# A change to a kernel

A Trainium2 kernel in raw Bass. Each change is traced through the code before it is run; then its result is given, and at the end why.

## The inputs

From the reference program:

~~~python
kernel_name = 'mk_conv_attn_hybrid_d2_conv_nhwc512_r4_eaf68a'
~~~

The reference program's inputs, by name, type and shape:

~~~text
x: float32 [16, 16, 16, 128]
L0_conv_w_qkv: float32 [1536, 128]
L0_conv_pos_embedding: float32 [15, 15]
L0_conv_w_out: float32 [128, 512]
L0_conv_b_out: float32 [128]
L1_attn_w_qkv: float32 [128, 384]
L1_attn_b_qkv: float32 [384]
L1_attn_w_out: float32 [128, 128]
L1_attn_b_out: float32 [128]
L1_ffn_router_w: float32 [8, 128]
L1_ffn_router_b: float32 [8]
L1_ffn_fc1_w: float32 [8, 512, 128]
L1_ffn_fc1_b: float32 [8, 512]
L1_ffn_fc2_w: float32 [8, 128, 256]
L1_ffn_fc2_b: float32 [8, 128]
~~~

## The kernel

This version passes the check below. Parts that the changes do not touch are left out, as marked.

~~~python
import numpy as np
import concourse.bass as bass
from concourse import mybir
from contextlib import ExitStack
B, C = 16, 128
TOK = 256
NTOK = B * TOK
H0, D0 = 16, 32
NCH = H0 * D0 // 128
WIN = 64
NWIN = TOK // WIN
H1, D1 = 8, 16
PAD1 = 32
QK1 = 2 * C
PIECES = 3
HROWS = PIECES * D1
MROW = 2 * HROWS
NPAIR = H1 // 2
W1COLS = 3 * C
E, HID, TOPK = 8, 256, 2
NFC = E * HID // 128
TS = 256
NS = TS // 128
REGION = NTOK
NULL_ROW = E * REGION
NT = (TOPK * NTOK - E) // TS + E
ROW = C + 2
WT = 4 * 128 + 2 * C + 5
STG = 4
XB = 6
YB = 3
GRP = 512
NGRP = NTOK // GRP
MAXT = NTOK // TS
AU, BU = 4, 8
GU = 10
QUAD = 4
ST_LAG = 5
PTBUFS = 8
TB = 4
RBUFS = 4
GATHER_AWAKE = 32
SCALE0 = D0 ** -0.5
SCALE1 = C ** -0.5
EPS = 1e-5
C0_DMAS, C1_DMAS, F_DMAS = (2 + NCH) * 16, 13 * 16, 16
GN_FIRST = B // 4
class Image:
    def __init__(self, j, half, par):
        self.j, self.half, self.par = j, half, par
    def cols(self, width):
        return slice(self.j * width, (self.j + 1) * width)
def wait(eng, sem, value):
    if value <= 0:
        return
    eng.wait_ge(sem, value)
def chunk_use(n):
    return n + n // NCH
def value_use(pr):
    return (NCH + 1) * pr + NCH
def turned_head(J, prev, n):
    k = n - ST_LAG
    if k >= 0:
        return [] if J is None else [(J, k)]
    return [] if prev is None else [(prev, k + BU)]
def maxima(J, prev, n):
    if n == QUAD:
        return [] if J is None else [(J, 0)]
    return [(prev, 1)] if n == 0 and prev is not None else []
def four_heads(J, n):
    return [(J, {3: 0, 5: QUAD}[n])] if J is not None and n in (3, 5) else []
def turned(J, prev, n):
    if n % 2:
        return []
    u = n // 2 - 1
    return [(x, u % AU) for x in ((J if u >= 0 else prev),) if x is not None]
def applied(J, prev, n):
    return turned(J, prev, n - 1) if n % 2 else []
def values_made(G, A, n):
    if n % NCH:
        return []
    return [(x, (n // NCH - 1) % 2) for x in ((G if n else A),) if x is not None]
def hybrid_kernel(nc, x_tok, x_ch, w0, wo0, bo0, pos, mask, ident_d, gmat_d, sel_d, iota_d,
                  w1, bq1, bk1, bv1, wo1, bo1, rw, rb, f1, f1b, f2, f2b, out):
    f32, f32r, u32 = mybir.dt.float32, mybir.dt.float32r, mybir.dt.uint32
    ALU, ACT, AX = mybir.AluOpType, mybir.ActivationFunctionType, mybir.AxisListType
    ctx = ExitStack()
    with ctx:
        def sb(name, shape, dt=f32):
            return ctx.enter_context(nc.sbuf_tensor(name, shape, dt))
        def sem(name):
            return ctx.enter_context(nc.semaphore(name))
        def sem2(name):
            return [sem(f"{name}{p}") for p in range(2)]
        ident = sb("ident", [128, 128])
# ... lines 96 to 100 left out
        half = sb("half", [128, B])
# ... lines 102 to 104 left out
        bo1s = sb("bo1s", [128, 2, C])
# ... lines 106 to 114 left out
        step_n = sb("step_n", [128, MAXT])
        upto = sb("upto", [128, E, E])
        tile_n = sb("tile_n", [128, NT])
        row_n = sb("row_n", [128, NS])
        spare = sb("spare", [128, NT, NS])
        ones = sb("ones", [128, 128])
        later = sb("later", [128, 128])
        laterf = sb("laterf", [128, 128], mybir.dt.int32)
        ebase = sb("ebase", [128, E])
        tokid = sb("tokid", [128, 2 * B, 2], u32)
        tn2 = sb("tn2", [128, 2, 2, C])
        rec = sb("rec", [128, RBUFS, 2, 2, ROW])
        lg = sb("lg", [128, 2, E])
        mx8 = sb("mx8", [128, 2, 8])
        ix8 = sb("ix8", [128, 2, 8], u32)
        rdel = sb("rdel", [128, 2, 1])
        rexp = sb("rexp", [128, 2, 1])
        rden = sb("rden", [128, 2, 1])
        chose = sb("chose", [128, 2, 2, E])
        both = sb("both", [128, 2, 2, E])
        ahead = sb("ahead", [128, 2, E])
        place = sb("place", [128, 2, E])
        mine = sb("mine", [128, 2, 2, E])
        slotf = sb("slotf", [128, 2, 2])
        slot = sb("slot", [128, RBUFS, 2, 2], u32)
        ot1 = sb("ot1", [128, 2, TOK])
        on1 = sb("on1", [128, 2, H1, D1])
        rco = sb("rco", [128, 2, H1])
        o1 = sb("o1", [128, TOK])
        t1b = sb("t1b", [128, TB, 2, C])
        t2 = sb("t2", [128, 2, C])
        st2, mv2, rs2 = sb("st2", [128, 2, 6]), sb("mv2", [128, 2, 2]), sb("rs2", [128, 2])
        with ExitStack() as first:
            def sf(name, shape):
                return first.enter_context(nc.sbuf_tensor(name, shape, f32))
# ... lines 150 to 156 left out
        def sa_(name, shape, dt=f32):
            return attention.enter_context(nc.sbuf_tensor(name, shape, dt))
# ... lines 159 to 169 left out
        st1, mv1, rs1, tn1 = sa_("st1", [128, 2, 6]), sa_("mv1", [128, 2, 2]), sa_("rs1", [128, 2]), sa_("tn1", [128, 2, C])
# ... lines 171 to 176 left out
        t1 = sa_("t1", [128, 2, C])
# ... lines 178 to 183 left out
        v1 = sa_("v1", [128, 2, 2, H1, PAD1])
        pa = sa_("pa", [128, AU, 8, WIN])
        mxa = sa_("mxa", [128, 2, 8])
        sma = sa_("sma", [128, 2, 8])
        rca = sa_("rca", [128, 2, 8])
        pta = sa_("pta", [128, 2, 512])
        mxb = sa_("mxb", [128, 2, 2, H1])
        ptb = sa_("ptb", [128, PTBUFS, 2, TOK])
        attention.close()
        ws = sb("ws", [128, STG, WT])
        xt2 = sb("xt2", [128, XB, NS, ROW])
        xs = sb("xs", [C, 2, TS])
        sil = sb("sil", [128, 2, 2, TS])
# ... lines 197 to 221 left out
        slots = nc.dram_tensor("slots", (NULL_ROW + TS, ROW), f32).ap()
        ysl = nc.dram_tensor("ysl", (TOPK * NTOK + NT * TS, C), f32).ap()
        def bank(name):
            return ctx.enter_context(nc.psum_tensor(name, [128, 512], f32))
        pG, pM, pSA, pSB, pTB, pOB = (bank(n) for n in ("pG", "pM", "pSA", "pSB", "pTB", "pOB"))
        pTO = ctx.enter_context(nc.psum_tensor("pTO", [128, 2, 512], f32))
# ... lines 228 to 243 left out
        sa_mm, sa_add, sa_max, sa_sub, sa_exp, sa_sum, sa_rcp, sa_nrm = (
            sem(n) for n in ("sa_mm", "sa_add", "sa_max", "sa_sub", "sa_exp", "sa_sum", "sa_rcp", "sa_nrm"))
        ta_mm, ta_ev, oa_mm, oa_ev = (sem(n) for n in ("ta_mm", "ta_ev", "oa_mm", "oa_ev"))
        sb_mm, sb_max, mt_mm, mt_ev, st_mm, st_exp = (
            sem(n) for n in ("sb_mm", "sb_max", "mt_mm", "mt_ev", "st_mm", "st_exp"))
# ... lines 249 to 252 left out
        m_xb, m_o, m_t, m_st, m_ag, m_eps, m_pow, m_tn, m_T, m_hi, m_lo, m_klo, m_q, m_qhi, m_qlo = (
            sem(n) for n in ("m_xb", "m_o", "m_t", "m_st", "m_ag", "m_eps", "m_pow", "m_tn", "m_T", "m_hi", "m_lo",
                             "m_klo", "m_q", "m_qhi", "m_qlo"))
        m_v, m_vev, m_tb = (sem(n) for n in ("m_v", "m_vev", "m_tb"))
        r_o, r_t, r_st, r_ag, r_eps, r_pow, r_tn, r_T, r_f, r_lg, r_lgev, r_two = (
            sem(n) for n in ("r_o", "r_t", "r_st", "r_ag", "r_eps", "r_pow", "r_tn", "r_T", "r_f",
                             "r_lg", "r_lgev", "r_two"))
# ... lines 260 to 264 left out
        z_pool, z_later = sem("z_pool"), sem("z_later")
# ... lines 266 to 283 left out
        LAGS = (2, 1, 0, -1, -2, -3, -4, -5, -6)
        def peeled(i):
            return [Image(i + lag, (i + lag) // 2, (i + lag) % 2) if 0 <= i + lag < B else None for lag in LAGS]
        def pipeline(iteration, after=None):
            for i in range(-2, B + 6):
                iteration(*peeled(i))
                if after is not None:
                    after(i)
        def rows_landed(eng):
            for b in range(YB):
                eng.wait_ge(y_dma[b], 16 * NS * ((NT - 1 - b) // YB + 1))
        def projection(J, use):
            return pM if J.j < 2 and use % 2 else pG
        def projection_read(J, use):
            return J.j * GU + use - (1 if J.j < 2 else 0)
        GN_PARTS = (range(0, GN_FIRST), range(GN_FIRST, B))
# ... lines 300 to 365 left out
            def after(i):
                if i == B:
                    sp.wait_ge(sa_mm, B * AU)
                    sp.wait_ge(oa_mm, B * AU)
                    sp.dma_start(fw[:, :, 0:4 * 128], f1.rearrange("p (e k) -> p e k", e=E)).then_inc(d_fw, 16)
                    sp.dma_start(fw[:, :, 4 * 128:4 * 128 + 2 * C], f2.rearrange("p (e k) -> p e k", e=E)).then_inc(d_fw, 16)
                    sp.dma_start(fw[:, :, WT - 5:WT - 1], f1b.rearrange("p (e k) -> p e k", e=E)).then_inc(d_fw, 16)
                    sp.dma_start(fw[:, :, WT - 1], f2b.rearrange("e c -> c e"), allow_slow_non_contiguous=True)\
                      .then_inc(d_fw, 16)
# ... lines 375 to 393 left out
                sp.dma_start(out_v[g], yc[:, 0, g, :].rearrange("p (s c) -> p s c", c=C)).then_inc(o_dma, 16)
            sp.wait_ge(o_dma, 16 * NGRP)
        @block.gpsimd
        def _(pool):
            pool.memset(half[:, :], -0.5).then_inc(z_half, 1)
            pool.wait_ge(z_half, 1)
            pool.memset(ones[:, :], 1.0).then_inc(z_pool, 1)
            def group_roots(part):
                t = slice(GN_PARTS[part].start, GN_PARTS[part].stop)
                pool.wait_ge(gn_eps, part + 1)
                pool.tensor_tensor(grs[:, t], gsq[:, t], half[:, t], ALU.pow).then_inc(gn_pow, 1)
                pool.wait_ge(gn_pow, part + 1)
            group_roots(0)
            def image(j):
                return Image(j, j // 2, j % 2)
            def departures(K, n):
# ... lines 410 to 420 left out
                return [(image(K.j - 1), sk) for sk in before] + [(K, sk) for sk in at_once]
            def depart(K, n):
                for J, (s, k) in departures(K, n):
                    if (s, k) == (0, 0):
                        scatter_ready(J)
                    scatter(J, s, k)
            def scatter_ready(J):
                pool.wait_ge(r_two, J.j + 1)
                pool.wait_ge(z_slot[J.par], J.half * 16 + 16)
                pool.wait_ge(q_w2, J.j + 1)
                pool.wait_ge(q_slot, J.j + 1)
            def scatter(J, s, k):
                pool.indirect_dma_start(
                    slots, bass.IndirectOffsetOnAxis(ap=slot[:, J.j % RBUFS, k, s:s + 1], axis=0),
                    rec[:, J.j % RBUFS, s, k, :], None).then_inc(slot_dma[J.j % RBUFS], 16)
            def iteration(X, G, A, M, Bm, T, R, L, K):
                if X is not None and X.j == GN_FIRST:
                    group_roots(1)
                if X is not None and X.j == 1:
                    pool.memset(ahead[:, :, :], 0.0)
                    pool.memset(both[:, :, :, :], 0.0).then_inc(z_pool, 1)
                    pool.iota(laterf[:, :], [[1, 128]], base=0, channel_multiplier=-1).then_inc(z_pool, 1)
                    pool.iota(tokid[:, :, :].rearrange("p (g s) k -> p g s k", s=4), [[GRP, NGRP], [1, 4], [NTOK, 2]], base=0,
                              channel_multiplier=4).then_inc(z_pool, 1)
                    pool.iota(ebase[:, :], [[REGION, E]], base=0, channel_multiplier=0,
                              allow_small_or_imprecise_dtypes=True).then_inc(z_pool, 1)
                    pool.iota(step_n[:, :], [[TS, MAXT]], base=0, channel_multiplier=0, allow_small_or_imprecise_dtypes=True)
                    pool.iota(tile_n[:, :], [[1, NT]], base=0, channel_multiplier=0, allow_small_or_imprecise_dtypes=True)
# ... lines 449 to 451 left out
                    pool.iota(upto[:, :, :], [[1, E], [-1, E]], base=0, channel_multiplier=0,
                              allow_small_or_imprecise_dtypes=True).then_inc(z_pool, 1)
                if X is not None and X.j in (2, 3):
                    pool.memset(kbd1[X.par][:, :, :, :].bitcast(f32), 0.0).then_inc(z_k1, 1)
                    own_row = kbd1[X.par].rearrange("p (g c) a k -> p g (c a) k", g=2).bitcast(f32)
                    pool.wait_ge(z_k1, 2 * QUAD * X.par + 1)
                    for r in range(QUAD):
                        pool.memset(own_row[MROW:MROW + r + 1, :, r, :], 1.0).then_inc(z_k1, 1)
                    for r in range(1, QUAD):
                        pool.wait_ge(z_k1, 2 * QUAD * X.par + r + 2)
                        pool.memset(own_row[MROW:MROW + r, :, r, :], 0.0).then_inc(z_k1, 1)
                    pool.wait_ge(z_k1, 2 * QUAD * (X.par + 1))
                if X is not None and X.j == 3:
                    pool.memset(v1[:, :, :, :, D1:], 1.0).then_inc(z_pool, 1)
                for n in range(8):
                    if n == 0 and M is not None:
                        if M.j == 0:
                            pool.wait_ge(d_c0, C0_DMAS)
                        pool.wait_ge(xt_dma[M.par], M.half * 16 + 16)
                        pool.tensor_tensor(xt[:, M.par, :, :], xt[:, M.par, :, :], bo0s[:, :, :],
                                           ALU.add).then_inc(m_xb, 1)
                    if n == 4 and M is not None:
                        pool.wait_ge(m_eps, M.j + 1)
                        pool.tensor_tensor(rs1[:, :], rs1[:, :], half[:, 0:2], ALU.pow).then_inc(m_pow, 1)
                    if n == 5 and M is not None:
                        pool.wait_ge(m_t, M.j + 1)
                        wait(pool, r_t, M.j - TB + 1)
                        pool.tensor_tensor(t1b[:, M.j % TB, :, :], t1[:, :, :], bo1s[:, :, :], ALU.add).then_inc(m_tb, 1)
                    if n == 3 and R is not None:
                        pool.wait_ge(r_eps, R.j + 1)
                        pool.tensor_tensor(rs2[:, :], rs2[:, :], half[:, 0:2], ALU.pow).then_inc(r_pow, 1)
                    if n == 3 and K is not None:
                        pool.wait_ge(q_place, K.j + 1)
                        wait(pool, q_fin, K.j * 3)
                        pool.tensor_tensor(mine[:, :, :, :], chose[:, :, :, :],
                                           place[:, :, :].unsqueeze(1).to_broadcast([128, 2, 2, E]), ALU.mult).then_inc(q_mine, 1)
                    if n == 6 and L is not None:
                        pool.wait_ge(q_top, L.j * 3 + 3)
                        wait(pool, q_a1, L.j)
                        wait(pool, q_pos, L.j - 1)
                        pool.tensor_tensor(both[:, L.par, :, :], chose[:, 0, :, :], chose[:, 1, :, :], ALU.add).then_inc(q_both, 1)
                    if n == 3:
                        depart(K, n)
                    if n == 7 and L is not None:
                        if L.j == 0:
                            pool.wait_ge(z_pool, 4)
                        pool.wait_ge(r_tn, L.j + 1)
                        wait(pool, slot_dma[L.j % RBUFS], L.j // RBUFS * 64)
                    if A is not None and n % 2 == 0:
                        u = n // 2
                        pool.wait_ge(sa_max, A.j * AU + (u + 1))
                        pool.tensor_tensor(pa[:, u, :, :], pa[:, u, :, :],
                                           mxa[:, u % 2, :].unsqueeze(2).to_broadcast([128, 8, WIN]),
                                           ALU.subtract).then_inc(sa_sub, 1)
                    if A is not None and n % 2 == 1:
                        u = n // 2
# ... lines 508 to 524 left out
                    if n == 7 and L is not None:
                        for k in range(2):
                            pool.tensor_copy(rec[:, L.j % RBUFS, :, k, 0:C], tn2[:, L.par, :, :])
                        pool.tensor_copy(rec[:, L.j % RBUFS, :, :, C + 1].bitcast(u32),
                                         tokid[:, L.j * 2:L.j * 2 + 2, :])\
                            .then_inc(r_two, 1)
                    if n != 3:
                        depart(K, n)
            pipeline(iteration)
            for t in range(NT):
                pool.wait_ge(e_dst, 2 * t + 2)
                pool.wait_ge(y_w, t + 1)
                for n in range(NS):
                    pool.indirect_dma_start(ysl, bass.IndirectOffsetOnAxis(ap=dst[:, t % YB, n:n + 1], axis=0),
# ... lines 539 to 543 left out
        def _(a):
# ... lines 545 to 550 left out
            a.activation(wvh[:, :], wvs, ACT.Copy).then_inc(c_act, 1)
            def iteration(X, G, A, M, Bm, T, R, L, K):
                def keys_or_queries(n):
                    a.wait_ge(g_mm, G.j * GU + (chunk_use(n) + 1))
                    if n < NCH:
                        wait(a, sa_mm, (G.j - 1) * AU)
                        a.activation(k0[:, G.par, n, :], projection(G, chunk_use(n))[:, 0:TOK], ACT.Copy).then_inc(g_ev, 1)
                    else:
                        wait(a, sa_mm, (G.j - 1) * AU)
                        if G.j < 2:
                            a.wait_ge(c_dve, (WVL, W1L)[G.j])
                        a.activation(q0[:, G.par, n - NCH, :], projection(G, chunk_use(n))[:, 0:TOK], ACT.Copy,
                                     scale=SCALE0).then_inc(g_ev, 1)
                for n in range(8):
                    if Bm is not None and n == 0:
                        a.wait_ge(m_v, Bm.j + 1)
                        wait(a, ob_mm, (Bm.j - 1) * BU)
                        a.activation(v1[:, Bm.par, :, :, 0:D1], pM[:, 0:TOK].rearrange("p (a h d) -> p a h d", a=2, d=D1),
# ... lines 569 to 641 left out
            def after(i):
                if i == -1:
                    a.wait_ge(d_c1, C1_DMAS)
                    a.activation(w1s[:, 0:C], w1s[:, 0:C], ACT.Copy, scale=SCALE1).then_inc(c_act, 1)
                    a.wait_ge(c_act, W1S)
                    a.activation(w1h[:, :], w1s, ACT.Copy).then_inc(c_act, 1)
                    a.activation(bq1x[:, :], bq1s[:, :], ACT.Copy, scale=SCALE1).then_inc(c_act, 1)
# ... lines 649 to 654 left out
            def weights(t):
                if t >= STG:
                    a.wait_ge(y_ev, t - STG + 1)
                e = a.value_load(t_exp[0:1, t:t + 1], min_val=0, max_val=E - 1)
                a.activation(ws[:, t % STG, :], fw[:, bass.ds(e, 1), :].rearrange("p a k -> p (a k)"), ACT.Copy)\
                 .then_inc(e_w, 1)
            def gate(t):
                a.wait_ge(e_w, t + 1)
                a.wait_ge(e_h1, t + 1)
                wait(a, e_gat, t - 1)
                for c in range(2):
                    last = a.activation(sil[:, t % 2, c, :], (pSA, pSB)[t % 2][:, c * TS:(c + 1) * TS], ACT.Silu,
                                        bias=ws[:, t % STG, WT - 5 + c:WT - 4 + c])
                last.then_inc(e_sil, 1)
            def evict(t):
                a.wait_ge(e_y, t + 1)
                wait(a, y_T, t - 1)
                a.activation(yt[:, t % 2, :], (pOB, pOA)[t % 2][:, 0:TS], ACT.Identity,
                             bias=ws[:, t % STG, WT - 1:WT]).then_inc(y_ev, 1)
# ... lines 674 to 686 left out
        def _(v):
# ... lines 688 to 702 left out
            def group_variance(images, part):
                t = slice(images.start, images.stop)
                v.wait_ge(gn_mm, part)
                v.tensor_copy(gsum[:, t, :], pOB[:, 2 * t.start:2 * t.stop].rearrange("p (b t) -> p b t", t=2))\
                 .then_inc(gn_cp, 1)
                v.wait_ge(gn_cp, part)
                v.tensor_tensor(gsq[:, t], gsum[:, t, 0], gsum[:, t, 0], ALU.mult).then_inc(gn_own, 1)
                v.wait_ge(gn_own, 5 * part - 1)
                v.tensor_tensor(gsq[:, t], gsum[:, t, 1], gsq[:, t], ALU.subtract).then_inc(gn_own, 1)
                v.wait_ge(gn_own, 5 * part)
                v.tensor_scalar(gsq[:, t], gsq[:, t], EPS, None, ALU.add).then_inc(gn_eps, 1)
# ... lines 714 to 728 left out
            def iteration(X, G, A, M, Bm, T, R, L, K):
                for n in range(8):
# ... lines 731 to 771 left out
                    if K is not None and n == 4:
                        v.wait_ge(q_mine, K.j + 1)
                        v.tensor_reduce(slotf[:, :, :], mine[:, :, :, :], AX.X, ALU.add).then_inc(q_fin, 1)
                    if K is not None and n == 5:
                        v.wait_ge(q_fin, K.j * 3 + 3)
                        wait(v, slot_dma[K.j % RBUFS], K.j // RBUFS * 64)
                        v.tensor_copy(slot[:, K.j % RBUFS, :, :], slotf[:, :, :]).then_inc(q_slot, 1)
                    if M is not None and n == 3:
                        v.wait_ge(m_o, M.j + 1)
                        v.wait_ge(m_xb, M.j + 1)
                        wait(v, m_tb, M.j)
                        v.tensor_tensor(t1[:, :, :], pM[:, 0:TOK].rearrange("p (s c) -> p s c", s=2),
                                        xt[:, M.par, :, :], ALU.add).then_inc(m_t, 1)
                        v.wait_ge(m_t, M.j + 1)
                        for s in range(2):
                            last = v.bn_stats(st1[:, s, :], t1[:, s, :])
                        last.then_inc(m_st, 1)
                    if R is not None and n == 2:
                        v.wait_ge(r_o, R.j + 1)
                        v.wait_ge(m_tb, R.j + 1)
                        wait(v, res_dma, R.j * 16)
                        v.tensor_tensor(t2[:, :, :], pOB[:, 0:TOK].rearrange("p (s c) -> p s c", s=2),
                                        t1b[:, R.j % TB, :, :], ALU.add).then_inc(r_t, 1)
                    if T is not None and n == 7:
                        heads = pOB[:, :].rearrange("p (s h e) -> p s h e", s=2, e=PAD1)
                        v.wait_ge(ot_mm, T.j + 1)
                        v.reciprocal(rco[:, :, :], heads[:, :, :, D1]).then_inc(ot_rcp, 1)
                        wait(v, on_mm, T.j)
                        v.wait_ge(ot_rcp, T.j + 1)
                        v.tensor_tensor(on1[:, :, :, :], heads[:, :, :, 0:D1],
                                        rco[:, :, :].unsqueeze(3).to_broadcast([128, 2, H1, D1]), ALU.mult).then_inc(ot_nrm, 1)
                    if M is not None and n == 6:
                        v.wait_ge(m_qhi, M.j + 1)
                        v.scalar_tensor_tensor(kst1[:, 1, :], pM[:, 0:TOK], bk1s[:, 0:1], kst1[:, 0, :].bitcast(f32),
                                               ALU.add, ALU.subtract).then_inc(m_klo, 1)
                        v.scalar_tensor_tensor(qst1[:, 2, :], pM[:, TOK:2 * TOK], bq1x[:, 0:1], qst1[:, 0, :].bitcast(f32),
                                               ALU.add, ALU.subtract).then_inc(m_qlo, 1)
                    if M is not None and n == 3:
                        v.wait_ge(m_st, M.j + 1)
                    if Bm is not None:
                        bank = (pSB, pSA)[n % 2]
                        v.wait_ge(sb_mm, Bm.j * BU + (n + 1))
                        v.tensor_reduce(mxb[:, Bm.par, n % 2, n // 2 * 2:n // 2 * 2 + 2], bank[:, :].rearrange("p (a k) -> p a k", a=2), AX.X,
                                        ALU.max, negate=True).then_inc(sb_max, 1)
                    if M is not None and n == 3:
                        for s in range(2):
                            last = v.bn_aggr(mv1[:, s, :], st1[:, s, :])
                        last.then_inc(m_ag, 1)
                        v.wait_ge(m_ag, M.j + 1)
                        v.tensor_scalar(rs1[:, :], mv1[:, :, 1], EPS, None, ALU.add).then_inc(m_eps, 1)
                    if A is not None and n % 4 == 0:
                        if A.j == 0 and n == 0:
                            v.wait_ge(c_dve, BIAS)
                        for u, bank in ((n // 2, pSA), (n // 2 + 1, pTA)):
                            v.wait_ge(sa_mm, A.j * AU + (u + 1))
                            wait(v, ta_mm, (A.j - 1) * AU + (n // 2 + 2))
                            v.tensor_tensor(pa[:, n // 2:n // 2 + 2, :, :].rearrange("p g (c r) k -> p g c r k", r=2)
                                            [:, :, :, u % 2, :],
                                            bank[:, :].rearrange("p (r c k) -> p r c k", r=2, c=NCH),
                                            bias0[:, :, :, :].rearrange("p r x y -> p r (x y)").unsqueeze(2)
                                            .to_broadcast([128, 2, NCH, WIN]), ALU.add).then_inc(sa_add, 1)
                    if M is not None and n == 4:
                        wait(v, m_T, M.j)
                        v.wait_ge(m_pow, M.j + 1)
                        for s in range(2):
                            last = v.tensor_scalar(tn1[:, s, :], t1[:, s, :],
                                                   mv1[:, s, 0:1], rs1[:, s:s + 1], ALU.subtract, ALU.mult)
                        last.then_inc(m_tn, 1)
                    if R is not None and n == 4:
                        wait(v, r_two, R.j - 1)
                        v.wait_ge(r_pow, R.j + 1)
                        for s in range(2):
                            last = v.tensor_scalar(tn2[:, R.par, s, :], t2[:, s, :],
                                                   mv2[:, s, 0:1], rs2[:, s:s + 1], ALU.subtract, ALU.mult)
                        last.then_inc(r_tn, 1)
                    if A is not None and n % 2 == 0:
                        u = n // 2
                        b = u % 2
                        v.wait_ge(sa_add, A.j * AU + (u // 2 * 2 + 2))
                        wait(v, sa_sub, A.j * AU + (u - 1))
                        v.tensor_reduce(mxa[:, b, :], pa[:, u, :, :], AX.X, ALU.max).then_inc(sa_max, 1)
                    if M is not None and n == 5:
                        v.wait_ge(m_hi, M.j + 1)
                        v.tensor_tensor(t1l[:, :], pM[:, 0:TOK], t1h[:, :].bitcast(f32),
                                        ALU.subtract).then_inc(m_lo, 1)
                    if A is not None and n % 2 == 1:
                        u = n // 2
                        b = u % 2
                        v.wait_ge(sa_exp, A.j * AU + (u + 1))
                        v.tensor_reduce(sma[:, b, :], pa[:, u, :, :], AX.X, ALU.add).then_inc(sa_sum, 1)
                    if R is not None and n == 2:
                        v.wait_ge(r_t, R.j + 1)
                        for s in range(2):
                            last = v.bn_stats(st2[:, s, :], t2[:, s, :])
                        last.then_inc(r_st, 1)
                        v.wait_ge(r_st, R.j + 1)
                    if A is not None and n % 2 == 1:
                        v.wait_ge(sa_sum, A.j * AU + (u + 1))
                        wait(v, sa_nrm, A.j * AU + (u - 1))
                        v.reciprocal(rca[:, b, :], sma[:, b, :]).then_inc(sa_rcp, 1)
                    if R is not None and n == 2:
                        for s in range(2):
                            last = v.bn_aggr(mv2[:, s, :], st2[:, s, :])
                        last.then_inc(r_ag, 1)
                    if R is not None and n == 2:
                        v.wait_ge(r_ag, R.j + 1)
                        v.tensor_scalar(rs2[:, :], mv2[:, :, 1], EPS, None, ALU.add).then_inc(r_eps, 1)
# ... lines 879 to 888 left out
            def after(i):
                if i == -1:
                    v.wait_ge(c_act, W1H)
                    v.tensor_tensor(w1l[:, :], w1s, w1h[:, :].bitcast(f32), ALU.subtract).then_inc(c_dve, 1)
                    group_variance(GN_PARTS[1], 2)
            pipeline(iteration, after)
            v.wait_ge(ob_mm, B * BU)
            v.wait_ge(q_a1, B)
            v.tensor_tensor(total[:, :], ahead[:, 1, :], both[:, (B - 1) % 2, 1, :], ALU.add).then_inc(t_tot, 1)
            v.wait_ge(z_pool, 6)
            v.tensor_scalar(upto[:, :, :], upto[:, :, :], 0.0, None, ALU.is_ge).then_inc(t_chain, 1)
            v.wait_ge(t_mm, 1)
            v.tensor_copy(cnt[:, :], pM[:, 0:E]).then_inc(t_cnt, 1)
            v.wait_ge(t_cnt, 1)
            v.tensor_tensor(over[:, :, :], cnt[:, :].unsqueeze(2).to_broadcast([128, E, MAXT]),
                            step_n[:, :].unsqueeze(1).to_broadcast([128, E, MAXT]), ALU.is_gt).then_inc(t_chain, 1)
            v.wait_ge(t_chain, 2)
            v.tensor_reduce(tiles_e[:, :], over[:, :, :], AX.X, ALU.add).then_inc(t_chain, 1)
            v.wait_ge(t_chain, 3)
            v.tensor_tensor(sums_e[:, :, :], tiles_e[:, :].unsqueeze(1).to_broadcast([128, E, E]), upto[:, :, :],
# ... lines 909 to 950 left out
            def tokens(t):
                v.wait_ge(e_xT, t + 1)
                wait(v, e_h2, t - 1)
                v.tensor_copy(xs[:, t % 2, :], pG[:, 0:TS]).then_inc(e_x, 1)
            def gated(t):
                v.wait_ge(e_h2, t + 1)
                v.wait_ge(e_sil, t + 1)
                wait(v, e_y, t - 1)
                for c in range(2):
                    last = v.scalar_tensor_tensor(act[:, t % 2, c, :], (pTA, pTB)[t % 2][:, c * TS:(c + 1) * TS],
                                                  ws[:, t % STG, WT - 3 + c:WT - 2 + c], sil[:, t % 2, c, :],
                                                  ALU.add, ALU.mult)
                last.then_inc(e_gat, 1)
            def rows_out(t):
                v.wait_ge(x_dma[t % XB], 16 * (t // XB + 1))
                wait(v, y_dma[t % YB], 16 * NS * (t // YB))
                wait(v, e_dst, 2 * t)
                v.tensor_tensor(dsf[:, :], xt2[:, t % XB, :, C + 1].bitcast(u32), valid[:, t, :], ALU.mult)\
                 .then_inc(e_dst, 1)
                v.wait_ge(e_dst, 2 * t + 1)
                v.tensor_tensor(dst[:, t % YB, :], dsf[:, :], unused[:, t, :], ALU.add).then_inc(e_dst, 1)
            def weighted(t):
                v.wait_ge(y_T, t + 1)
                v.tensor_tensor(yo[:, t % YB, :, :], pM[:, 0:TS].rearrange("p (s c) -> p s c", s=NS),
                                xt2[:, t % XB, :, C:C + 1].to_broadcast([128, NS, C]), ALU.mult).then_inc(y_w, 1)
# ... lines 976 to 997 left out
        def _(pe):
            def split_product(out_, wh, wl, xh, xl):
                pe.matmul(out_, wh, xh, start=True, stop=False)
                pe.matmul(out_, wl, xh, start=False, stop=False)
                return pe.matmul(out_, wh, xl, start=False, stop=True)
            def keep_awake(bank, count):
                for _ in range(count):
                    pe.matmul(bank[:, :], w0h[:, 0:128], w0h[:, 0:512], start=True, stop=True)
            def group_means(part):
                images = GN_PARTS[part]
                pe.wait_ge(gn_e2, part + 1)
                pe.matmul(pOB[:, 2 * images.start:2 * images.stop], gmat,
                          gmv[:, images.start:images.stop, :].rearrange("p b t -> p (b t)"),
                          start=True, stop=True).then_inc(gn_mm, 1)
            pe.wait_ge(d_gm, 16)
            group_means(0)
            def iteration(X, G, A, M, Bm, T, R, L, K):
# ... lines 1015 to 1029 left out
                for n in range(8):
# ... lines 1031 to 1143 left out
                    for J, u in turned(A, M, n):
# ... lines 1145 to 1149 left out
                        if A is not None and n % 4 == 0:
                            pe.wait_ge(sa_add, A.j * AU + n // 2 + 2)
                        for jj in range(4):
                            mm = pe.transpose(pTA[:, jj * 128:(jj + 1) * 128],
                                              pa[:, u, 2 * jj:2 * jj + 2, :].rearrange("p h k -> p (h k)"),
                                              ident[:, :])
                        mm.then_inc(ta_mm, 1)
                    for J, q in maxima(Bm, T, n):
                        pe.wait_ge(sb_max, J.j * BU + QUAD * (q + 1))
                        wait(pe, st_exp, J.j * BU + QUAD * q)
                        for qc in range(2):
                            mm = pe.matmul(pTB[MROW:MROW + QUAD, qc * 128:(qc + 1) * 128],
                                           mxb[:, J.par, qc, QUAD * q:QUAD * (q + 1)], ident[:, :], start=True, stop=True)
                        mm.then_inc(mt_mm, 1)
                    if M is not None and n == 4:
                        pe.wait_ge(m_tn, M.j + 1)
                        for s in range(2):
                            mm = pe.transpose(pM[:, s * 128:(s + 1) * 128], tn1[:, s, :], ident[:, :])
                        mm.then_inc(m_T, 1)
# ... lines 1169 to 1194 left out
                    if L is not None and n == 1:
                        pe.wait_ge(r_f, L.j + 1)
                        if Bm is not None:
                            pe.wait_ge(m_vev, Bm.j + 1)
                        else:
                            wait(pe, r_lgev, L.j)
# ... lines 1201 to 1205 left out
                    if K is not None and n == 1:
# ... lines 1207 to 1209 left out
                            pe.wait_ge(r_lgev, B)
                        if K.j == 0:
                            pe.wait_ge(z_pool, 1)
                            pe.wait_ge(z_later, 1)
                        pe.matmul(pM[:, 2 * E:4 * E], later[:, :], both[:, K.par, :, :].rearrange("p s e -> p (s e)"),
                                  start=True, stop=False)
                        pe.matmul(pM[:, 2 * E:4 * E], ones[:, :], ahead[:, :, :].rearrange("p s e -> p (s e)"),
                                  start=False, stop=True).then_inc(q_pos, 1)
            pipeline(iteration)
            pe.wait_ge(t_tot, 1)
            pe.wait_ge(q_place, B)
            pe.matmul(pM[:, 0:E], ones[:, :], total[:, :], start=True, stop=True).then_inc(t_mm, 1)
            def turn_tokens(t):
                pe.wait_ge(x_dma[t % XB], 16 * (t // XB + 1))
                wait(pe, e_x, t)
                for n in range(NS):
                    mm = pe.transpose(pG[:, n * 128:(n + 1) * 128], xt2[:, t % XB, n, 0:C], ident[:, :])
                mm.then_inc(e_xT, 1)
            def hidden(t, first_piece, bank, done):
                for c in range(2):
                    w = slice((first_piece + c) * 128, (first_piece + c + 1) * 128)
                    mm = pe.matmul(bank[:, c * TS:(c + 1) * TS], ws[:, t % STG, w], xs[:, t % 2, :],
                                   start=True, stop=True)
                mm.then_inc(done, 1)
            def projected(t):
                y = (pOB, pOA)[t % 2]
                pe.wait_ge(e_gat, t + 1)
                wait(pe, y_ev, t - 1)
                for c in range(2):
                    w = slice(4 * 128 + c * C, 4 * 128 + (c + 1) * C)
                    mm = pe.matmul(y[:, 0:TS], ws[:, t % STG, w], act[:, t % 2, c, :], start=(c == 0), stop=(c == 1))
                mm.then_inc(e_y, 1)
            def turn_rows(t):
                pe.wait_ge(y_ev, t + 1)
                if t == 0:
                    pe.wait_ge(t_cnt, 1)
                wait(pe, y_w, t)
                for n in range(NS):
                    mm = pe.transpose(pM[:, n * 128:(n + 1) * 128], yt[:, t % 2, n * 128:(n + 1) * 128], ident[:, :])
                mm.then_inc(y_T, 1)
            for _ in range(GATHER_AWAKE):
                pe.matmul(pOB[:, 0:128], ones[:, :], later[:, :], start=True, stop=True)
            turn_tokens(0)
            for t in range(NT + 2):
                if t < NT:
                    pe.wait_ge(e_w, t + 1)
                    pe.wait_ge(e_x, t + 1)
                    wait(pe, e_sil, t - 1)
# ... lines 1258 to 1266 left out
def kernel(x, L0_conv_w_qkv, L0_conv_pos_embedding, L0_conv_w_out, L0_conv_b_out, L1_attn_w_qkv, L1_attn_b_qkv,
# ... lines 1268 to 1271 left out
    def host(a):
        return np.asarray(a)
# ... lines 1274 to 1287 left out
    iota = np.tile(np.arange(E, dtype=np.float32), (128, 1))
    def padded(a):
        a = a.reshape((H1, D1) + a.shape[1:])
        return np.concatenate([a, np.zeros_like(a)], axis=1).reshape((H1 * PAD1,) + a.shape[2:])
    w1 = host(L1_attn_w_qkv)
    bq = host(L1_attn_b_qkv)
    def twice(a):
        a = a.reshape(a.shape[:-1] + (2, 1, 64))
        return np.concatenate([a, a], axis=-2).reshape(a.shape[:-3] + (QK1,))
# ... lines 1297 to 1323 left out
    args = [nc.dram_tensor(n, a.shape, mybir.dt.from_np(a.dtype), kind="ExternalInput").ap()
            for n, a in arrays.items()]
    out = nc.dram_tensor("out_dram", (NTOK, C), mybir.dt.float32, kind="ExternalOutput").ap()
# ... lines 1327 to 1331 left out
~~~

## The check

Each version is built for the chip and then run in the instruction-level simulator with its race detector on. The run must end, and the outputs must be finite and agree with the reference within bounds. A version can fail by a data race, a semaphore race, a deadlock, NaN or inf, wrong values, a read of memory that it has not written, or a refusal by the build. The simulator fills memory that was never written with NaN and refuses most reads of bytes that still belong to an earlier tile. The race detector takes semaphore waits and drains, with what follows from them, as order. Queue order serves between TensorE's matmuls and transposes, except in the row-tile case below; on another engine it does not order a compute instruction's write after an earlier compute instruction's read, whatever the distance. It also counts as data races, when nothing orders them, two engines on one PSUM bank and 32-partition quadrant, reads included; two matmuls from different row tiles of one tiling mode into one bank and quadrant; and two Pool instructions in which different Q7 cores both read or both write the same 16 partitions, the cores being counted from each operand's start partition. A wait on an engine's compute instruction covers its earlier compute instructions. Most reads of SBUF or PSUM bytes last written under another tensor's name are refused, padding included.

## Change 1, to the kernel above

~~~diff
--- before.py
+++ after.py
@@ -82,7 +82,7 @@
     return [(x, (n // NCH - 1) % 2) for x in ((G if n else A),) if x is not None]
 def hybrid_kernel(nc, x_tok, x_ch, w0, wo0, bo0, pos, mask, ident_d, gmat_d, sel_d, iota_d,
                   w1, bq1, bk1, bv1, wo1, bo1, rw, rb, f1, f1b, f2, f2b, out):
-    f32, f32r, u32 = mybir.dt.float32, mybir.dt.float32r, mybir.dt.uint32
+    f32, f32r, bf16, u32 = mybir.dt.float32, mybir.dt.float32r, mybir.dt.bfloat16, mybir.dt.uint32
     ALU, ACT, AX = mybir.AluOpType, mybir.ActivationFunctionType, mybir.AxisListType
     ctx = ExitStack()
     with ctx:
@@ -118,7 +118,8 @@
         row_n = sb("row_n", [128, NS])
         spare = sb("spare", [128, NT, NS])
         ones = sb("ones", [128, 128])
-        later = sb("later", [128, 128])
+        onesb = sb("onesb", [128, 128], bf16)
+        later = sb("later", [128, 128], bf16)
         laterf = sb("laterf", [128, 128], mybir.dt.int32)
         ebase = sb("ebase", [128, E])
         tokid = sb("tokid", [128, 2 * B, 2], u32)
@@ -131,8 +132,8 @@
         rexp = sb("rexp", [128, 2, 1])
         rden = sb("rden", [128, 2, 1])
         chose = sb("chose", [128, 2, 2, E])
-        both = sb("both", [128, 2, 2, E])
-        ahead = sb("ahead", [128, 2, E])
+        both = sb("both", [128, 2, 2, E], bf16)
+        ahead = sb("ahead", [128, 2, E], bf16)
         place = sb("place", [128, 2, E])
         mine = sb("mine", [128, 2, 2, E])
         slotf = sb("slotf", [128, 2, 2])
@@ -187,7 +188,8 @@
         sma = sa_("sma", [128, 2, 8])
         rca = sa_("rca", [128, 2, 8])
         pta = sa_("pta", [128, 2, 512])
-        mxb = sa_("mxb", [128, 2, 2, H1])
+        mxb = sa_("mxb", [128, 2, 2, 2, MROW + QUAD], f32r)
+        identr = sa_("identr", [128, 128], f32r)
         ptb = sa_("ptb", [128, PTBUFS, 2, TOK])
         attention.close()
         ws = sb("ws", [128, STG, WT])
@@ -397,6 +399,7 @@
         def _(pool):
             pool.memset(half[:, :], -0.5).then_inc(z_half, 1)
             pool.wait_ge(z_half, 1)
+            pool.memset(onesb[:, :], 1.0)
             pool.memset(ones[:, :], 1.0).then_inc(z_pool, 1)
             def group_roots(part):
                 t = slice(GN_PARTS[part].start, GN_PARTS[part].stop)
@@ -463,20 +466,15 @@
                     pool.wait_ge(z_k1, 2 * QUAD * (X.par + 1))
                 if X is not None and X.j == 3:
                     pool.memset(v1[:, :, :, :, D1:], 1.0).then_inc(z_pool, 1)
+                    pool.memset(mxb[:, :, :, :, 0:MROW].bitcast(f32), 0.0).then_inc(z_pool, 1)
                 for n in range(8):
                     if n == 0 and M is not None:
                         if M.j == 0:
                             pool.wait_ge(d_c0, C0_DMAS)
+                            pool.tensor_copy(identr[:, :], ident[:, :]).then_inc(z_pool, 1)
                         pool.wait_ge(xt_dma[M.par], M.half * 16 + 16)
                         pool.tensor_tensor(xt[:, M.par, :, :], xt[:, M.par, :, :], bo0s[:, :, :],
                                            ALU.add).then_inc(m_xb, 1)
-                    if n == 4 and M is not None:
-                        pool.wait_ge(m_eps, M.j + 1)
-                        pool.tensor_tensor(rs1[:, :], rs1[:, :], half[:, 0:2], ALU.pow).then_inc(m_pow, 1)
-                    if n == 5 and M is not None:
-                        pool.wait_ge(m_t, M.j + 1)
-                        wait(pool, r_t, M.j - TB + 1)
-                        pool.tensor_tensor(t1b[:, M.j % TB, :, :], t1[:, :, :], bo1s[:, :, :], ALU.add).then_inc(m_tb, 1)
                     if n == 3 and R is not None:
                         pool.wait_ge(r_eps, R.j + 1)
                         pool.tensor_tensor(rs2[:, :], rs2[:, :], half[:, 0:2], ALU.pow).then_inc(r_pow, 1)
@@ -490,8 +488,9 @@
                         wait(pool, q_a1, L.j)
                         wait(pool, q_pos, L.j - 1)
                         pool.tensor_tensor(both[:, L.par, :, :], chose[:, 0, :, :], chose[:, 1, :, :], ALU.add).then_inc(q_both, 1)
-                    if n == 3:
-                        depart(K, n)
+                    if n == 3 and M is not None:
+                        pool.wait_ge(m_eps, M.j + 1)
+                        pool.tensor_tensor(rs1[:, :], rs1[:, :], half[:, 0:2], ALU.pow).then_inc(m_pow, 1)
                     if n == 7 and L is not None:
                         if L.j == 0:
                             pool.wait_ge(z_pool, 4)
@@ -528,8 +527,11 @@
                         pool.tensor_copy(rec[:, L.j % RBUFS, :, :, C + 1].bitcast(u32),
                                          tokid[:, L.j * 2:L.j * 2 + 2, :])\
                             .then_inc(r_two, 1)
-                    if n != 3:
-                        depart(K, n)
+                    if n == 5 and M is not None:
+                        pool.wait_ge(m_t, M.j + 1)
+                        wait(pool, r_t, M.j - TB + 1)
+                        pool.tensor_tensor(t1b[:, M.j % TB, :, :], t1[:, :, :], bo1s[:, :, :], ALU.add).then_inc(m_tb, 1)
+                    depart(K, n)
             pipeline(iteration)
             for t in range(NT):
                 pool.wait_ge(e_dst, 2 * t + 2)
@@ -800,19 +802,23 @@
                         v.wait_ge(ot_rcp, T.j + 1)
                         v.tensor_tensor(on1[:, :, :, :], heads[:, :, :, 0:D1],
                                         rco[:, :, :].unsqueeze(3).to_broadcast([128, 2, H1, D1]), ALU.mult).then_inc(ot_nrm, 1)
+                    if M is not None and n == 3:
+                        v.wait_ge(m_st, M.j + 1)
+                    if Bm is not None:
+                        bank = (pSB, pSA)[n % 2]
+                        v.wait_ge(sb_mm, Bm.j * BU + (n + 1))
+                        r = MROW + n // 2 % 2 * 2
+                        if Bm.j == 0:
+                            v.wait_ge(z_pool, 8)
+                        v.tensor_reduce(mxb[:, Bm.par, n // QUAD, n % 2, r:r + 2],
+                                        bank[:, :].rearrange("p (a k) -> p a k", a=2), AX.X,
+                                        ALU.max, negate=True).then_inc(sb_max, 1)
                     if M is not None and n == 6:
                         v.wait_ge(m_qhi, M.j + 1)
                         v.scalar_tensor_tensor(kst1[:, 1, :], pM[:, 0:TOK], bk1s[:, 0:1], kst1[:, 0, :].bitcast(f32),
                                                ALU.add, ALU.subtract).then_inc(m_klo, 1)
                         v.scalar_tensor_tensor(qst1[:, 2, :], pM[:, TOK:2 * TOK], bq1x[:, 0:1], qst1[:, 0, :].bitcast(f32),
                                                ALU.add, ALU.subtract).then_inc(m_qlo, 1)
-                    if M is not None and n == 3:
-                        v.wait_ge(m_st, M.j + 1)
-                    if Bm is not None:
-                        bank = (pSB, pSA)[n % 2]
-                        v.wait_ge(sb_mm, Bm.j * BU + (n + 1))
-                        v.tensor_reduce(mxb[:, Bm.par, n % 2, n // 2 * 2:n // 2 * 2 + 2], bank[:, :].rearrange("p (a k) -> p a k", a=2), AX.X,
-                                        ALU.max, negate=True).then_inc(sb_max, 1)
                     if M is not None and n == 3:
                         for s in range(2):
                             last = v.bn_aggr(mv1[:, s, :], st1[:, s, :])
@@ -830,6 +836,12 @@
                                             bank[:, :].rearrange("p (r c k) -> p r c k", r=2, c=NCH),
                                             bias0[:, :, :, :].rearrange("p r x y -> p r (x y)").unsqueeze(2)
                                             .to_broadcast([128, 2, NCH, WIN]), ALU.add).then_inc(sa_add, 1)
+                    if A is not None and n % 4 == 0:
+                        u = n // 2
+                        b = u % 2
+                        v.wait_ge(sa_add, A.j * AU + (u // 2 * 2 + 2))
+                        wait(v, sa_sub, A.j * AU + (u - 1))
+                        v.tensor_reduce(mxa[:, b, :], pa[:, u, :, :], AX.X, ALU.max).then_inc(sa_max, 1)
                     if M is not None and n == 4:
                         wait(v, m_T, M.j)
                         v.wait_ge(m_pow, M.j + 1)
@@ -844,12 +856,6 @@
                             last = v.tensor_scalar(tn2[:, R.par, s, :], t2[:, s, :],
                                                    mv2[:, s, 0:1], rs2[:, s:s + 1], ALU.subtract, ALU.mult)
                         last.then_inc(r_tn, 1)
-                    if A is not None and n % 2 == 0:
-                        u = n // 2
-                        b = u % 2
-                        v.wait_ge(sa_add, A.j * AU + (u // 2 * 2 + 2))
-                        wait(v, sa_sub, A.j * AU + (u - 1))
-                        v.tensor_reduce(mxa[:, b, :], pa[:, u, :, :], AX.X, ALU.max).then_inc(sa_max, 1)
                     if M is not None and n == 5:
                         v.wait_ge(m_hi, M.j + 1)
                         v.tensor_tensor(t1l[:, :], pM[:, 0:TOK], t1h[:, :].bitcast(f32),
@@ -869,6 +875,12 @@
                         v.wait_ge(sa_sum, A.j * AU + (u + 1))
                         wait(v, sa_nrm, A.j * AU + (u - 1))
                         v.reciprocal(rca[:, b, :], sma[:, b, :]).then_inc(sa_rcp, 1)
+                    if A is not None and n % 4 == 1:
+                        u = n // 2 + 1
+                        b = u % 2
+                        v.wait_ge(sa_add, A.j * AU + (u // 2 * 2 + 2))
+                        wait(v, sa_sub, A.j * AU + (u - 1))
+                        v.tensor_reduce(mxa[:, b, :], pa[:, u, :, :], AX.X, ALU.max).then_inc(sa_max, 1)
                     if R is not None and n == 2:
                         for s in range(2):
                             last = v.bn_aggr(mv2[:, s, :], st2[:, s, :])
@@ -1156,10 +1168,12 @@
                         mm.then_inc(ta_mm, 1)
                     for J, q in maxima(Bm, T, n):
                         pe.wait_ge(sb_max, J.j * BU + QUAD * (q + 1))
+                        if J.j == 0 and q == 0:
+                            pe.wait_ge(z_pool, 9)
                         wait(pe, st_exp, J.j * BU + QUAD * q)
                         for qc in range(2):
-                            mm = pe.matmul(pTB[MROW:MROW + QUAD, qc * 128:(qc + 1) * 128],
-                                           mxb[:, J.par, qc, QUAD * q:QUAD * (q + 1)], ident[:, :], start=True, stop=True)
+                            mm = pe.matmul(pTB[0:MROW + QUAD, qc * 128:(qc + 1) * 128], mxb[:, J.par, q, qc, :],
+                                           identr[:, :], start=True, stop=True)
                         mm.then_inc(mt_mm, 1)
                     if M is not None and n == 4:
                         pe.wait_ge(m_tn, M.j + 1)
@@ -1213,7 +1227,7 @@
                             pe.wait_ge(z_later, 1)
                         pe.matmul(pM[:, 2 * E:4 * E], later[:, :], both[:, K.par, :, :].rearrange("p s e -> p (s e)"),
                                   start=True, stop=False)
-                        pe.matmul(pM[:, 2 * E:4 * E], ones[:, :], ahead[:, :, :].rearrange("p s e -> p (s e)"),
+                        pe.matmul(pM[:, 2 * E:4 * E], onesb[:, :], ahead[:, :, :].rearrange("p s e -> p (s e)"),
                                   start=False, stop=True).then_inc(q_pos, 1)
             pipeline(iteration)
             pe.wait_ge(t_tot, 1)
@@ -1248,7 +1262,7 @@
                     mm = pe.transpose(pM[:, n * 128:(n + 1) * 128], yt[:, t % 2, n * 128:(n + 1) * 128], ident[:, :])
                 mm.then_inc(y_T, 1)
             for _ in range(GATHER_AWAKE):
-                pe.matmul(pOB[:, 0:128], ones[:, :], later[:, :], start=True, stop=True)
+                pe.matmul(pOB[:, 0:128], ones[:, :], ones[:, :], start=True, stop=True)
             turn_tokens(0)
             for t in range(NT + 2):
                 if t < NT:
~~~

### Trace

1. The hunks, in order.
- Adds the `bf16` name; `onesb` is new; `later`, `both` and `ahead` become bf16.
- `mxb` becomes `[128, 2, 2, 2, 100]` f32r; new `identr`, f32r, both in the attention space.
- Pool: `onesb` memset before `ones`; `mxb[..., 0:96]` memset and an `identr` copy, each incrementing `z_pool`.
- Pool: the `rs1` pow moves from n=4 to n=3; the `t1b` add goes after the A work of n=5; `depart` at n=3 goes after the A work.
- DVE: the `mxb` reduction gets new indices and a wait on `z_pool` 8, and now precedes `m_klo`/`m_qlo`.
- DVE: the `mxa` maximum for u=0,2 moves ahead of the `tn1` work; u=1,3 move from n=2,6 to n=1,5.
- PE: the maxima product writes `pTB[0:100]` from f32r operands, with a wait on `z_pool` 9; `onesb` pairs with `ahead`; the warm-up loop uses `ones` twice.

2. Are the bf16 counts exact? `both` is a sum of two selection masks, so it holds small integers. `total` is `ahead[:, 1]` plus the last `both`, so `ahead` is a running count per partition. Over 16 images of two 128-token rows it stays at or below 32 per expert. bf16 holds integers exactly to 256. `later` is a 0/1 mask, and TensorE accumulates in fp32. Positions up to 4096 appear in PSUM and in `place`, still f32. Writers of `ahead` and `later` are partly left out, but a change of output dtype keeps these values exact.

3. Does each matmul pair match? `later` with `both` is bf16 with bf16; `onesb` with `ahead` likewise. `total` with `ones` stays with `ones` f32, and the warm-up is now f32 with f32, where keeping `later` would have mixed dtypes. `onesb` is written before `ones` on Pool, and PE's `z_pool` 1 wait covers the earlier Pool instruction. Closed.

4. The `z_pool` numbers. `ones` gives 1; at X.j=1 `both` gives 2, `laterf` 3, `tokid` 4, `ebase` 5. DVE waits for 6 before it changes `upto`, so `upto` is 6 unless a left-out line increments; an increment there would leave the passing version's wait short of `upto`. At X.j=3 `v1` is 7 and `mxb` is 8. With X=i+2 and M=i-1, X.j=3 and M.j=0 both occur at i=1, and the X block comes first in the body. Hence `identr` is 9. DVE waits 8 and PE waits 9 at Bm.j=0, which is i=2. Pool reaches both writes without needing anything from Bm.j=0. No cycle.

5. Is every byte of `mxb` written before it is read? Columns 0:96 come from the memset. For n=0..3 the q index is 0, qc is n%2, and r is 96, 96, 98, 98; for n=4..7 q is 1 with the same columns. PE reads `mxb[:, par, q, qc, :]` after `sb_max` J*8+4(q+1). The four reductions fill 96:100 of both qc slots. Head order in 96..99 matches the old `QUAD*q` slice. Reuse of a parity comes two images later, through `sb_mm` of the later image, which PE issues after the old read in its own queue.

6. Do the early writes at i=1 hit storage from `first`? `mxb` now covers bytes beyond its old end, and a `first` tensor may have lain there. At i=0 Pool waits for `sa_max` of A.j=0. DVE makes that after `group_variance(GN_PARTS[1], 2)`, which waits `gn_mm` 2, and PE's second mean product follows all the statistics. `w1l` and its `W1H` wait also precede on DVE. The contents of `first` are left out, so only the statistics and these weights are closed. `kbd1` at i=0 and `v1` at i=1 are attention tensors written by Pool under the same order.

7. Is `ident` present when Pool copies it? The DMA line is left out. Pool waits `d_c0`; PE transposes with `ident` at i=0, n=2. Pool's `sa_max` 4 wait follows `sa_add` 4 and `sa_mm` 4, which probably come after that PE use. This is supported, though not printed in full.

8. The product now also writes rows 0:96 of `pTB`, with `start=True`. Could it destroy transposed scores in quadrants 0 to 2? Before it PE waits `st_exp` J*8+4q. For (Bm,0) at n=4 that is every head of earlier images. For (T,1) at n=0 it is heads 0..3, where heads 0..2 were issued at n=5..7 and head 3 at n=0 by `turned_head`. All issued heads have then been read, so nothing live remains in the lower rows. The next head must already avoid the unread maxima in quadrant 3; that wait is left out, yet it serves the other quadrants too. The contraction has 128 rows, so row tiles do not arise.

9. Legality and value of f32r. The operands are both f32r, the output is 100 partitions and 128 columns, fp32 in one bank. DVE writes `mxb` as f32r in a max reduction; Pool writes `identr` as f32r; the zero memset goes through an f32 bitcast, the same form used on `kbd1`. The Trainium skill does not say whether a builder check covers an f32r max output; a maximum accumulates no sum. Rounding the softmax shift changes numerator and denominator alike, so it cancels.

10. DVE maxima at n=1 and n=5. n=1 gives u=1, b=1: the wait is `sa_sub` A*4+0, covering the previous image's u=3 reader of `mxa[1]`. n=5 gives u=3: A*4+2 covers u=1, subtracted by Pool at n=2. `sa_add` waits are A*4+2 and A*4+4, produced at n=0 and n=4. The u=0 and u=2 waits are A*4-1 and A*4+1. `sa_max` increments still run in order u=0,1,2,3. The new block reassigns `u` only after `rca` has used it; whether the left-out tail reads `u` is not shown.

11. Pool's pow at n=3 waits `m_eps`. DVE makes `m_eps` at n=3 before its u=1 sum, needing `m_t`, `m_xb`, the previous `m_tb` and the Bm reduction. DVE's n=1 sum needs Pool's n=0 subtraction, already issued, and `q_mine` K.j+1 is first awaited at n=4. Pool's u=1 normalisation comes later, and PE wants it at n=4. No loop. `rs1` is rewritten only after the awaited `m_pow`.

12. `t1b` moved within n=5: `m_t` and `r_t` M.j-3 still free slot M.j%4, and DVE rewrites `t1` only after `m_tb` M.j. The departures at n=3 only come later on Pool; nothing in the u=1 normalisation waits for a scatter. Closed.

13. DVE at n=6 now reduces `sb_mm` 7 before `m_klo`/`m_qlo`. A hang would need PE or ACT to want those two before issuing score 7. PE's lines there are left out, so this remains a limited risk. Growth is 3072 bytes in `mxb` plus 512 in `identr`; `later` and `onesb` cancel. The total cannot be formed.

14. No certain fault follows from the printed lines. The riskiest new access is the write to `pTB[0:96]`, closed by `wait(pe, st_exp, J.j * BU + QUAD * q)`. Residual risks are the n=6 order and unseen overlays. The forecast is a pass.

Verdict before the run: it passes the check (chance of passing: 82 in 100).

### Result

The version passed the check. It also gave the right result on a Trainium2 chip.

## Why change 1 passed

A near version read memory that it had not written, or went out of bounds:

~~~text
RuntimeError: Attempt to read data for sbuf tensor onesb (id: 29) accessed memory that's uninitialized
~~~

From that version to this one:

~~~diff
--- before.py
+++ after.py
@@ -400,4 +400,5 @@
             pool.memset(half[:, :], -0.5).then_inc(z_half, 1)
             pool.wait_ge(z_half, 1)
+            pool.memset(onesb[:, :], 1.0)
             pool.memset(ones[:, :], 1.0).then_inc(z_pool, 1)
             def group_roots(part):
~~~

`onesb` is a new tensor, and its only reader is PE's `pe.matmul(pM[:, 2 * E:4 * E], onesb[:, :], ahead...`. Nothing else writes it, so `pool.memset(onesb[:, :], 1.0)` must exist and must precede that read.

It has no increment of its own. Pool issues it just before `pool.memset(ones[:, :], 1.0).then_inc(z_pool, 1)`. PE waits `z_pool` 1 at K.j == 0, before the pair of matmuls. The check's rule that a wait on an engine's compute instruction covers its earlier compute instructions orders the write of `onesb` before the read.

The near version differs only by lacking that memset. Its message names `onesb` as uninitialized. The old `ones` fill could not serve, because `onesb` is another tensor, and the semaphore values were already satisfied without it. The deciding rule, that a version can fail by a read of memory that it has not written, comes from the check, and the message shows it for `onesb`.

The other exposed places hold as well. `mxb` columns 0:96 are filled before `z_pool` 8 and `identr` before 9. The wider write to `pTB[0:100]` follows the `st_exp` wait. The integers in `both` and `ahead`, at most 32 per partition, are exact in bf16.

The trace in hindsight. The forecast was right. Step 3 decided the place that the near version exposes: the `onesb` memset comes before the `ones` increment, and PE waits `z_pool` 1. Steps 2, 4, 5 and 8 close the bf16 counts, the semaphore numbers, the filled columns and the wider product.

One clause of step 6 is false: in the printed lines Pool fills `kbd1` for X.j == 2 at i=0 in the X block, before the n loop holds its first `sa_max` wait, so that write is not under the same order. `v1` and the new `mxb` fill at i=1 are. The change leaves `kbd1` alone, so the forecast did not depend on it. 

Step 14 ranked the `pTB[0:96]` write as riskiest; the near run shows that the unwritten `onesb` was another way to fail.

Steps 6, 7, 8, 10 and 13 rested partly on left-out lines. The pass settles, for the check, the overlays from `first`, the load of `ident`, the wait before the next head, the reuse of `u`, the DVE order at n=6 and the space. It also settles step 9's doubt about the f32r maximum.

To carry over. When a change gives a matmul a second constant in another dtype under a new name, find the write of that name, and check that semaphore waits or drains, with what follows from them, order it before the read: an increment that the reader waits for serves if it comes on that write or, where that write is a compute instruction, on a later compute instruction of the same engine.
